# A change to a kernel

A Trainium2 kernel in Tile for eight cores. Each change is traced through the code before it is run; then its result is given, and at the end why.

## The inputs

From the reference program:

~~~python
kernel_name = 'mk_seq_postln_d1_jaxref_r8_14a54f'
~~~

The reference program's inputs, by name, type and shape, before any split over the cores:

~~~text
L0_attn_hidden_states: bfloat16 [2, 512, 512]
L0_attn_Wq: bfloat16 [512, 4096]
L0_attn_Wk: bfloat16 [512, 1024]
L0_attn_Wv: bfloat16 [512, 1024]
L0_attn_Wo: bfloat16 [4096, 512]
L0_ffn_W_base: bfloat16 [512, 512]
L0_ffn_b_base: bfloat16 [512]
L0_ffn_W_router: bfloat16 [8, 512]
L0_ffn_b_router: bfloat16 [8]
L0_ffn_lora_A: bfloat16 [8, 512, 16]
L0_ffn_lora_B: bfloat16 [8, 16, 512]
~~~

## The kernel

This version passes the check below.

~~~python
import concourse.bass as bass
import concourse.tile as tile
from concourse import mybir
from concourse.libnrt import PhysicalAddress, get_dma_mask_from_physical, logical_to_physical_core_id
BF = mybir.dt.bfloat16
F32 = mybir.dt.float32
ALU = mybir.AluOpType
ACT = mybir.ActivationFunctionType
AX = mybir.AxisListType
S, C, D = 512, 512, 128
SCALE = D ** -0.5
EPS = 1e-5
HG = ("core_b", "hbm")
def input_shard_spec():
    return {
        "L0_attn_hidden_states": ("core_a", None, None),
        "L0_attn_Wq": (None, HG),
        "L0_attn_Wk": (None, HG),
        "L0_attn_Wv": (None, HG),
        "L0_attn_Wo": (HG, None),
    }
ORDER = """
v.0 v.1 k.0 q.0.0 q.0.1 q.0.3 q.0.2 Q.0.3@D C.3 K.0@A V.0@A C.1 q.1.1 Q.0.2@A Q.0.0@D Q.0.1@D D.3 s.3.0.2
s.1.0.0 s.1.0.1 c.3.0.2 c.1.0.1 s.3.0.1 q.1.3 Q.1.1@A C.4 V.1@D s.2.0.0 e.1.0.1 s.2.0.2 m.1.0.1 e.3.0.2
c.1.0.0 c.2.0.0 s.3.0.0 c.3.0.1 e.1.0.0 s.2.0.1 e.2.0.0 s.0.0.0 Q.1.3@A c.3.0.0 q.1.2 c.2.0.2 Q.1.2@A a.1.0.0
e.2.0.2 c.0.0.0 q.1.0 e.3.0.1 k.1 a.1.0.1 n.1.0.0 c.2.0.1 Q.1.0@A e.3.0.0 s.3.0.3 n.1.0.1 c.3.0.3 v.2 K.1@A
s.3.1.3 e.2.0.1 v.3 s.1.1.1 V.2@A e.3.0.3 s.2.1.2 m.3.0.3 s.2.1.0 s.3.1.0 c.3.1.3 c.1.1.1 s.3.1.2 e.0.0.0
V.3@A e.1.1.1 t.1.0 c.2.1.0 a.3.0.0 e.2.1.0 c.3.1.2 m.2.0.2 n.3.0.0 a.3.0.1 o.1.0@A n.3.0.1 c.2.1.2 e.3.1.2
m.1.1.1 C.2 a.2.0.0 e.3.1.3 w.1.0 n.2.0.0 t.3.0 s.3.1.1 a.2.0.1 s.2.1.1 c.3.1.0 c.3.1.1 e.2.1.2 o.3.0@A
m.0.0.0 m.3.1.3 s.1.1.0 n.2.0.1 m.2.1.2 e.3.1.0 w.3.0 e.3.1.1 c.1.1.0 C.0 e.1.1.0 c.2.1.1 t.2.0 s.0.1.0
c.0.1.0 e.2.1.1 a.3.1.1 o.2.0@A a.3.1.0 a.1.1.0 a.2.1.1 e.0.1.0 a.2.1.0 m.0.1.0 n.3.1.1 n.3.1.0 a.1.1.1
n.2.1.1 n.2.1.0 t.3.1 n.1.1.0 w.2.0 o.3.1@A a.0.1.1 a.0.0.1 D.4 n.1.1.1 D.0 a.0.0.0 n.0.0.1 t.2.1 n.0.0.0
w.3.1 t.1.1 a.0.1.0 o.2.1@A w.2.1 p.3 o.1.1@A t.0.0 n.0.1.1 p.2 w.1.1 n.0.1.0 p.1 o.0.0@A x.3 l at.A.0 x.1 D.2
t.0.1 w.0.0 o.0.1@A w.0.1 x.2 at.A.2 L at.A.1 sel.A.0 sel.A.1 p.0 sel.A.2 b.3 D.1 b.2 r xt.A@A b.0 B.3@A R@A
bn.A B.2@D b.1 x.0 rz.A B.0@D rs.A B.1@D dg.A sp.A rh.A at.B.0 hT.A sel.B.0 y.A.0 xt.B@A y.A.1 gm.A ck res.A
hw.A lb.A rz.B rh.B bn.B y.B.0 rs.B fm dg.B b2.A r2.A sp.B hT.B n2.A y.B.1 res.B gm.B hw.B ff lb.B b2.B r2.B
n2.B fs sh.B sh.A
""".split()
def kernel(tc, ins, outs):
    nc = tc.nc
    x_d = ins["L0_attn_hidden_states"][0]
    out = outs[0]
    PSUM = bass.MemoryType.PSUM
    with (
        tc.tile_pool(name="const", bufs=1) as cp,
        tc.tile_pool(name="pt", bufs=20) as ptp,
        tc.tile_pool(name="work", bufs=2) as wp,
        tc.tile_pool(name="ps", bufs=8, space=PSUM) as psp,
    ):
        def bank(shape, dt=F32):
            return psp.tile(shape, dt, name="bank")
        def copy(eng, out, in_):
            if eng == "A":
                nc.scalar.copy(out=out, in_=in_)
            else:
                nc.vector.tensor_copy(out=out, in_=in_)
        def ctile(shape, dt, name):
            return cp.tile(shape, dt, name=name)
        ident = ctile([128, 128], BF, "ident")
        nc.gpsimd.memset(ident[:], 1.0)
        nc.gpsimd.affine_select(out=ident[:], in_=ident[:], pattern=[[-1, 128]], compare_op=ALU.is_equal,
                                fill=0.0, base=0, channel_multiplier=1)
        nc.scalar.preload_act_table_set("natural_log_exp_and_others")
        warm = ctile([128, 512], BF, "warm")
        nc.vector.memset(warm[:], 0.0)
        x_sb = ctile([128, 4, C], BF, "x_sb")
        x_r = x_d.rearrange("(t p) c -> p t c", p=128)
        wk = ctile([128, 4, 256], BF, "wk")
        wv = ctile([128, 4, 256], BF, "wv")
        wq = ctile([128, 4, 1024], BF, "wq")
        wq_r = ins["L0_attn_Wq"].rearrange("(t p) n -> p t n", p=128)
        for t in range(4):
            (nc.sync if t % 2 == 0 else nc.scalar).dma_start(out=x_sb[:, t:t + 1, :], in_=x_r[:, t:t + 1, :])
        ld = nc.sync.dma_start
        ld(out=wv[:], in_=ins["L0_attn_Wv"].rearrange("(t p) n -> p t n", p=128))
        ld(out=wk[:], in_=ins["L0_attn_Wk"].rearrange("(t p) n -> p t n", p=128))
        ld(out=wq[:, :, 0:256], in_=wq_r[:, :, 0:256])
        ld(out=wq[:, :, 256:512], in_=wq_r[:, :, 256:512])
        wb_n = ctile([128, 4, C], BF, "wb_n")
        ld(out=wb_n[:], in_=ins["L0_ffn_W_base"].rearrange("(t p) n -> p t n", p=128))
        ld(out=wq[:, :, 512:1024], in_=wq_r[:, :, 512:1024])
        wr_n = ctile([8, C], BF, "wr_n")
        ld(out=wr_n[:], in_=ins["L0_ffn_W_router"][:, :])
        lA = ctile([128, 4, 8, 16], BF, "lA")
        lA_d = ins["L0_ffn_lora_A"]
        for t in range(4):
            ld(out=lA[:, t], in_=lA_d[:, t * 128:(t + 1) * 128, :].rearrange("e p r -> p e r"))
        wo = ctile([128, 8, C], BF, "wo")
        ld(out=wo[:], in_=ins["L0_attn_Wo"].rearrange("(h p) n -> p h n", p=128))
        lB = ctile([128, C], BF, "lB")
        ld(out=lB[:], in_=ins["L0_ffn_lora_B"].rearrange("e r o -> (e r) o"))
        bb = ctile([128, C], BF, "bb")
        ld(out=bb[:], in_=ins["L0_ffn_b_base"][:].rearrange("(o n) -> o n", o=1).to_broadcast([128, C]))
        br = ctile([128, 8], BF, "br")
        ld(out=br[:], in_=ins["L0_ffn_b_router"][:].rearrange("(o n) -> o n", o=1).to_broadcast([128, 8]))
        avg = ctile([128, 128], BF, "avg")
        nc.vector.memset(avg[:], 1.0 / C)
        eps = ctile([128, 1], F32, "eps")
        nc.vector.memset(eps[:], EPS)
        sel = ctile([128, 224], BF, "sel")
        nc.gpsimd.memset(sel[:], 0.0)
        for k in range(4):
            nc.gpsimd.affine_select(out=sel[:, 96:128], in_=sel[:, 96:128], pattern=[[-64, 2], [-1, 16]],
                                    compare_op=ALU.not_equal, fill=1.0, base=-16 * k, channel_multiplier=1)
        v_sb = ctile([128, 4, 2, 129], BF, "v_sb")
        nc.vector.memset(v_sb[:, :, :, 128:129], 1.0)
        xT = ctile([128, 4, S], BF, "xT")
        kT = ctile([128, 2, S], BF, "kT")
        qT = ctile([128, 2, 4, 4, 128], BF, "qT")
        oT = ctile([128, 8, 4, 128], BF, "oT")
        o_all = ctile([128, 4, 8, 128], BF, "o_all")
        r_all = ctile([128, 4, 8], F32, "r_all")
        wbT = ctile([128, 4, C], BF, "wbT")
        wrT = ctile([128, 4, 8], BF, "wrT")
        invk = ctile([128, 8], F32, "invk")
        for j in range(8):
            nc.gpsimd.memset(invk[:, j:j + 1], 1.0 / (j + 1))
        zero8 = ctile([128, 8], F32, "zero8")
        nc.gpsimd.memset(zero8[:], 0.0)
        ones_c = ctile([128, 1], BF, "ones_c")
        nc.gpsimd.memset(ones_c[:], 1.0)
        parts = [ctile([128, C], BF, f"part{i}") for i in range(4)]
        recv = [ctile([128, C], BF, f"recv{i}") for i in range(4)]
        phases = {"A": [3, 2, 1], "B": [0]}
        pieces = {"A": [(0, 64), (64, 96)], "B": [(0, 32)]}
        gath = {f: [ctile([b - a, 8, C], BF, f"gath{f}{a}") for a, b in pieces[f]] for f in phases}
        for f in phases:
            for g in gath[f]:
                nc.gpsimd.memset(g[:], 0.0)
        flags = ctile([1, 32], BF, "flags")
        every = ctile([1, 8, 32], BF, "every")
        anybad = ctile([1, 1], mybir.dt.int32, "anybad")
        bad = ctile([128, 32], BF, "bad")
        P = {}
        ET = mybir.EngineType
        def x_trans(t):
            ps = bank([128, 4, 128], BF)
            for c in range(4):
                nc.tensor.transpose(ps[:, c], x_sb[:, t, c * 128:(c + 1) * 128], ident[:])
            copy("DA"[t % 2], xT[:, :, t * 128:(t + 1) * 128], ps[:])
        def v_mm(t):
            ps = P["v", t] = bank([128, 2, 128])
            for c in range(4):
                nc.tensor.matmul(ps[:], lhsT=xT[:, c, t * 128:(t + 1) * 128], rhs=wv[:, c, :], start=c == 0, stop=c == 3)
        def v_copy(t, eng):
            copy(eng, v_sb[:, t, :, 0:128], P["v", t][:])
        def k_mm(g):
            ps = P["k", g] = bank([128, S])
            for c in range(4):
                nc.tensor.matmul(ps[:], lhsT=wk[:, c, g * 128:(g + 1) * 128], rhs=xT[:, c, :], start=c == 0, stop=c == 3)
        def k_copy(g, eng):
            copy(eng, kT[:, g, :], P["k", g][:])
        def q_mm(g, h):
            ps = P["q", g, h] = bank([128, 4, 128])
            hh = g * 4 + h
            for c in range(4):
                nc.tensor.matmul(ps[:], lhsT=wq[:, c, hh * 128:(hh + 1) * 128], rhs=xT[:, c, :], start=c == 0, stop=c == 3)
        def q_copy(g, h, eng):
            copy(eng, qT[:, g, :, h, :], P["q", g, h][:])
        def s_mm(i, g, j):
            ps = P["s", i, g, j] = bank([128, 4, 128])
            nc.tensor.matmul(ps[:], lhsT=kT[:, g, j * 128:(j + 1) * 128], rhs=qT[:, g, i], start=True, stop=True)
        def s_clamp(i, g, j):
            ps = P["s", i, g, j]
            nc.vector.tensor_scalar(out=ps[:], in0=ps[:], scalar1=60.0 / SCALE, scalar2=-85.0 / SCALE, op0=ALU.min, op1=ALU.max)
        def s_exp(i, g, j):
            pt = P["p", i, g, j] = ptp.tile([128, 4, 128], BF, name="pt")
            nc.scalar.activation(out=pt[:], in_=P["s", i, g, j][:], func=ACT.Exp, scale=SCALE)
        def s_mask(i, g, j):
            pt = P["p", i, g, j]
            nc.gpsimd.affine_select(out=pt[:], in_=pt[:], pattern=[[0, 4], [1, 128]], compare_op=ALU.is_ge,
                                    fill=0.0, base=0, channel_multiplier=-1)
        def av_mm(i, g, p):
            av = P["a", i, g, p] = bank([128, 2, 129])
            for h in range(2):
                for j in range(i + 1):
                    nc.tensor.matmul(av[:, h], lhsT=P["p", i, g, j][:, p * 2 + h, :], rhs=v_sb[:, j, g, :], start=j == 0, stop=j == i)
        def av_norm(i, g, p):
            av, h = P["a", i, g, p], g * 4 + p * 2
            r = r_all[:, i, h:h + 2]
            nc.vector.reciprocal(out=r, in_=av[:, :, 128])
            nc.vector.tensor_tensor(out=o_all[:, i, h:h + 2, :], in0=av[:, :, 0:128],
                                    in1=r.unsqueeze(2).to_broadcast([128, 2, 128]), op=ALU.mult)
        def o_trans(i, g):
            ps = P["t", i, g] = bank([128, 4, 128], BF)
            for h in range(4):
                nc.tensor.transpose(ps[:, h], o_all[:, i, g * 4 + h, :], ident[:])
        def o_copy(i, g, eng):
            copy(eng, oT[:, g * 4:(g + 1) * 4, i, :], P["t", i, g][:])
        def wo_mm(i, half, src=oT):
            if half == 0:
                P["w", i] = bank([128, C])
            for h in range(half * 4, half * 4 + 4):
                nc.tensor.matmul(P["w", i][:], lhsT=src[:, h, i, :], rhs=wo[:, h, :], start=h == 0, stop=h == 7)
        def wo_part(i):
            nc.vector.scalar_tensor_tensor(out=parts[i][:], in0=x_sb[:, i, :], scalar=0.25, in1=P["w", i][:], op0=ALU.mult, op1=ALU.add)
        def wo_send(i):
            inc = cc.remote_dma_broadcast_einops(recv[i][:], parts[i][:], remote_sem=cc.sems[i], rearrange="R (S a) f -> S (R a) f")
            cc.wait_inc(cc.sems[i], inc, acquire=[recv[i][:]])
        def w_rows(o):
            return (wb_n[:, o], 128) if o < 4 else (wr_n[:], 8)
        def w_mean(o):
            w, n = w_rows(o)
            m = P["m", o] = ctile([128, 1], F32, f"wmean{o}")
            junk = wp.tile([128, C], BF, name="junk")
            nc.scalar.activation(out=junk[:n], in_=w, func=ACT.Copy, scale=1.0 / C, accum_out=m[:n])
        def w_center(o):
            w, n = w_rows(o)
            nc.vector.tensor_scalar(out=w, in0=w, scalar1=P["m", o][:n], scalar2=None, op0=ALU.subtract)
        def base_mm(o):
            ps = P["b", o] = bank([128, 4, 128], BF)
            for c in range(4):
                nc.tensor.transpose(ps[:, c], wb_n[:, o, c * 128:(c + 1) * 128], ident[:])
        def base_copy(o, eng):
            copy(eng, wbT[:, :, o * 128:(o + 1) * 128], P["b", o][:])
        def lora_mm():
            ps = P["l"] = bank([128, 128])
            for c in range(4):
                nc.tensor.matmul(ps[:], lhsT=avg[:], rhs=lA[:, c].rearrange("p e r -> p (e r)"), start=c == 0, stop=c == 3)
        def lora_center():
            lAv = lA[:].rearrange("p t e r -> p t (e r)")
            nc.vector.tensor_tensor(out=lAv, in0=lAv, in1=P["l"][:].unsqueeze(1).to_broadcast([128, 4, 128]), op=ALU.subtract)
        def router_mm():
            ps = P["r"] = bank([128, 4, 8], BF)
            for c in range(4):
                nc.tensor.transpose(ps[:, c], wr_n[:, c * 128:(c + 1) * 128], ident[0:8, 0:8])
        def router_copy(eng):
            copy(eng, wrT[:], P["r"][:])
        class Ffn:
            def __init__(self, f, qs, gath, sem):
                self.f, self.qs, self.gath, self.sem = f, qs, gath, sem
                self.T = 32 * len(qs)
            def sel_mm(self, s):
                if s == 0:
                    self.ps = bank([128, C])
                T, lo = self.T, 96 - 32 * s
                nc.tensor.matmul(self.ps[:T], lhsT=sel[:, lo:lo + T], rhs=recv[self.qs[s]][:], start=s == 0, stop=s == len(self.qs) - 1)
            def at_mm(self, s):
                if s == 0:
                    self.pt = bank([128, 4, 128])
                for c in range(4):
                    nc.tensor.matmul(self.pt[:, c, s * 32:s * 32 + 32], lhsT=recv[self.qs[s]][:, c * 128:(c + 1) * 128],
                                     rhs=sel[:, 96:128], start=True, stop=True)
            def xt_copy(self, eng):
                self.xt = wp.tile([128, 4, 128], BF, name="xt")
                copy(eng, self.xt[:, :, 0:self.T], self.pt[:, :, 0:self.T])
            def stats(self):
                T = self.T
                st = wp.tile([128, 6], F32, name="st")
                nc.vector.bn_stats(out=st[:T], in_=self.ps[:T])
                self.mv = mv = wp.tile([128, 2], F32, name="mv")
                nc.vector.bn_aggr(out=mv[:T], in_=st[:T])
            def rstd(self):
                T, mv = self.T, self.mv
                self.r3 = r3 = wp.tile([128, 4], F32, name="r3")
                nc.scalar.activation(out=r3[:T, 0:1], in_=mv[:T, 1:2], func=ACT.Ln, bias=eps[:T])
                nc.scalar.activation(out=r3[:T, 1:2], in_=r3[:T, 0:1], func=ACT.Exp, scale=-0.5)
                nc.scalar.activation(out=r3[:T, 2:3], in_=r3[:T, 0:1], func=ACT.Exp, scale=0.5)
            def diag(self):
                T, r3 = self.T, self.r3
                self.dg = dg = wp.tile([128, 128], BF, name="dg")
                nc.gpsimd.tensor_scalar(out=r3[:T, 3:4], in0=self.mv[:T, 1:2], scalar1=EPS, scalar2=EPS, op0=ALU.add, op1=ALU.mult)
                nc.gpsimd.tensor_scalar(out=dg[:T, :T], in0=ident[:T, :T], scalar1=r3[:T, 2:3], scalar2=None, op0=ALU.mult)
            def rz_mm(self):
                self.pz = pz = bank([128, 8])
                for c in range(4):
                    nc.tensor.matmul(pz[:self.T], lhsT=self.xt[:, c, 0:self.T], rhs=wrT[:, c, :], start=c == 0, stop=c == 3)
            def rh_mm(self):
                self.ph = ph = bank([128, 128])
                for c in range(4):
                    nc.tensor.matmul(ph[:, 0:self.T], lhsT=lA[:, c].rearrange("p e r -> p (e r)"), rhs=self.xt[:, c, 0:self.T], start=c == 0, stop=c == 3)
            def h_copy(self):
                self.hT = wp.tile([128, 128], F32, name="hT")
                nc.scalar.copy(out=self.hT[:, 0:self.T], in_=self.ph[:, 0:self.T])
            def sparse(self):
                T, pz = self.T, self.pz
                z = wp.tile([128, 8], F32, name="z")
                nc.vector.scalar_tensor_tensor(out=z[:T], in0=pz[:T], scalar=self.r3[:T, 1:2], in1=br[:T], op0=ALU.mult, op1=ALU.add)
                zs = wp.tile([128, 8], F32, name="zs")
                nc.vector.max(out=zs[:T], in_=z[:T])
                cum = wp.tile([128, 8], F32, name="cum")
                nc.vector.tensor_tensor_scan(out=cum[:T], data0=zs[:T], data1=zero8[:T], initial=-1.0, op0=ALU.add, op1=ALU.add)
                tau = wp.tile([128, 1], F32, name="tau")
                tj = wp.tile([128, 8], F32, name="tj")
                nc.vector.tensor_tensor_reduce(out=tj[:T], in0=cum[:T], in1=invk[:T], scale=1.0, scalar=-3.0e38,
                                               op0=ALU.mult, op1=ALU.max, accum_out=tau[:T])
                self.we = we = wp.tile([128, 8, 16], BF, name="we")
                nc.vector.tensor_scalar(out=we[:T], in0=z[:T].unsqueeze(2).to_broadcast([T, 8, 16]), scalar1=tau[:T], scalar2=0.0,
                                        op0=ALU.subtract, op1=ALU.max)
            def y_mm(self, half):
                if half == 0:
                    self.py = bank([128, C])
                for c in range(half * 2, half * 2 + 2):
                    nc.tensor.matmul(self.py[:self.T], lhsT=self.xt[:, c, 0:self.T], rhs=wbT[:, c, :], start=c == 0, stop=False)
            def resid_mm(self):
                T, xt, py = self.T, self.xt, self.py
                for c in range(4):
                    nc.tensor.matmul(py[:T, c * 128:(c + 1) * 128], lhsT=xt[:, c, 0:T], rhs=ident[:], start=False, stop=False)
                nc.tensor.matmul(py[:T], lhsT=self.dg[:T, :T], rhs=bb[:T], start=False, stop=False)
            def gate_mm(self):
                T = self.T
                self.pw = bank([128, 128])
                nc.tensor.matmul(self.pw[:, 0:T], lhsT=self.we[:T].rearrange("p e r -> p (e r)"), rhs=ident[:T, :T], start=True, stop=True)
            def gate(self):
                T = self.T
                self.hw = wp.tile([128, 128], BF, name="hw")
                nc.vector.tensor_tensor(out=self.hw[:, 0:T], in0=self.hT[:, 0:T], in1=self.pw[:, 0:T], op=ALU.mult)
            def lora_mm(self):
                nc.tensor.matmul(self.py[:self.T], lhsT=self.hw[:, 0:self.T], rhs=lB[:], start=False, stop=True)
            def stats2(self):
                T, py = self.T, self.py
                st = wp.tile([128, 6], F32, name="st")
                nc.vector.bn_stats(out=st[:T], in_=py[:T])
                self.mv2 = mv = wp.tile([128, 2], F32, name="mv2")
                nc.vector.bn_aggr(out=mv[:T], in_=st[:T])
            def rstd2(self):
                T = self.T
                self.rs = rs = wp.tile([128, 1], F32, name="rs")
                nc.scalar.activation(out=rs[:T], in_=self.mv2[:T, 1:2], func=ACT.Ln, bias=self.r3[:T, 3:4])
                nc.scalar.activation(out=rs[:T], in_=rs[:T], func=ACT.Exp, scale=-0.5)
            def norm2(self):
                T, mv, rs, py = self.T, self.mv2, self.rs, self.py
                self.yo = yo = wp.tile([128, C], BF, name="yo")
                nc.vector.tensor_scalar(out=yo[:T], in0=py[:T], scalar1=mv[:T, 0:1], scalar2=rs[:T], op0=ALU.subtract, op1=ALU.mult)
            def share(self):
                for arm in tc.SwitchCoreId([ET.Pool], n=256):
                    rank, node = arm.logical % 8, arm.node_id_4
                    phys = [logical_to_physical_core_id(arm.logical - rank + r, node) for r in range(8)]
                    masks = [get_dma_mask_from_physical(p, phys[0]) for p in phys]
                    root = PhysicalAddress.from_phys(phys[0], node_id=node)
                    for k, (a, b) in enumerate(pieces[self.f]):
                        cc.remote_dma(self.gath[k][:, rank, :], self.yo[a:b], remote_sem=cc.sems[self.sem + k], pid=root.pnc,
                                      routing_id=root.rid, dma_engine_mask=masks[rank])
                    if rank == 0:
                        for k, g in enumerate(self.gath):
                            cc.wait_inc(cc.sems[self.sem + k], sum(bin(m).count("1") for m in masks), acquire=[g[:]])
            def share_all(self):
                T, gath, yo = self.T, self.gath[0], self.yo
                inc = cc.remote_dma_broadcast_einops(gath[:], yo[:T], remote_sem=cc.sems[self.sem], repeat="R p f -> S p R f")
                cc.wait_inc(cc.sems[self.sem], inc, acquire=[gath[:]])
            def put(self, store):
                for k, (lo, hi) in enumerate(pieces[self.f]):
                    for s in range(lo // 32, hi // 32):
                        qi, p0 = self.qs[s], s * 32 - lo
                        for b in range(2):
                            store[b].dma_start(out=out[b, qi * 128:(qi + 1) * 128, :].rearrange("(r a) f -> a r f", r=8),
                                               in_=self.gath[k][p0 + b * 16:p0 + b * 16 + 16])
        def check_sums():
            rr = r_all[:].rearrange("p a b -> p (a b)")
            lim = ctile([128, 32], F32, "lim")
            nc.vector.tensor_scalar(out=lim[:], in0=rr, scalar1=1e-20, scalar2=1e20, op0=ALU.max, op1=ALU.min)
            nc.vector.tensor_tensor(out=bad[:], in0=lim[:], in1=rr, op=ALU.not_equal)
        def flag_mm():
            P["f"] = bank([1, 32])
            nc.tensor.matmul(P["f"][:], lhsT=ones_c[:], rhs=bad[:], start=True, stop=True)
        def flag_copy():
            nc.vector.tensor_copy(out=flags[:], in_=P["f"][:])
        def flag_send():
            inc = cc.remote_dma_broadcast_einops(every[:], flags[:], remote_sem=cc.sems[7], repeat="R p f -> S p R f")
            cc.wait_inc(cc.sems[7], inc, acquire=[every[:]])
        ffn = {f: Ffn(f, qs, gath[f], {"A": 4, "B": 6}[f]) for f, qs in phases.items()}
        steps = {
            "v": v_mm, "V": v_copy, "k": k_mm, "K": k_copy, "q": q_mm, "Q": q_copy,
            "s": s_mm, "c": s_clamp, "e": s_exp, "m": s_mask, "a": av_mm, "n": av_norm, "t": o_trans, "o": o_copy,
            "w": wo_mm, "p": wo_part, "x": wo_send,
            "C": w_mean, "D": w_center, "b": base_mm, "B": base_copy, "l": lora_mm, "L": lora_center, "r": router_mm, "R": router_copy,
            "ck": check_sums, "fm": flag_mm, "ff": flag_copy, "fs": flag_send,
        }
        for name, method in {"sel": "sel_mm", "at": "at_mm", "xt": "xt_copy", "bn": "stats", "rs": "rstd", "dg": "diag", "rz": "rz_mm",
                             "rh": "rh_mm", "hT": "h_copy", "sp": "sparse", "y": "y_mm", "res": "resid_mm", "gm": "gate_mm", "hw": "gate",
                             "lb": "lora_mm", "b2": "stats2", "r2": "rstd2", "n2": "norm2", "sh": "share"}.items():
            steps[name] = lambda f, *a, method=method: getattr(ffn[f], method)(*a)
        def step(token):
            token, _, eng = token.partition("@")
            name, *args = token.split(".")
            steps[name](*(int(a) if a.isdigit() else a for a in args), *([eng] if eng else []))
        with (
            tc.collective(replica_groups=[list(range(8))], shared_outs=[*(r[:] for r in recv), *(g[:] for f in phases for g in gath[f]), every[:]],
                          sems=8) as cc,
            tc.manual_schedule(engines={ET.PE, ET.Activation, ET.DVE, ET.Pool, ET.SP}),
        ):
            wps = bank([128, 512])
            for n in range(6):
                nc.tensor.matmul(wps[:], lhsT=warm[:, 0:128], rhs=warm[:], start=True, stop=True)
            for t in range(4):
                x_trans(t)
            for token in ORDER:
                step(token)
            nc.vector.tensor_reduce(out=anybad[:], in_=every[:], axis=AX.XY, op=ALU.max)
            for token in ORDER:
                if token[:2] == "sh":
                    ffn[token[3]].put((nc.sync, nc.scalar))
        flag = nc.values_load(anybad[0:1, 0:1], skip_runtime_bounds_check_because="only compared with 0")
        with tc.If(flag > 0, preferred_fallthrough_block=False):
            mask = ctile([128, 4, S], F32, "mask")
            nc.gpsimd.memset(mask[:], 0.0)
            nc.gpsimd.affine_select(out=mask[:], in_=mask[:], pattern=[[128, 4], [-1, S]], compare_op=ALU.is_ge,
                                    fill=-3.0e38, base=0, channel_multiplier=1)
            oT2 = ctile([128, 4, 8, 128], BF, "oT2")
            with tc.For_i(0, 4, 1) as i:
                for hh in range(8):
                    g, h = hh // 4, hh % 4
                    ps = bank([128, S])
                    nc.tensor.matmul(ps[:], lhsT=qT[:, g, bass.ds(i, 1), h, :], rhs=kT[:, g, :], start=True, stop=True)
                    sc = wp.tile([128, S], F32, name="sc")
                    nc.vector.tensor_tensor(out=sc[:], in0=ps[:], in1=mask[:, bass.ds(i, 1), :], op=ALU.add)
                    m = wp.tile([128, 4], F32, name="m")
                    nc.vector.reduce_max(out=m[:, 0:1], in_=sc[:], axis=AX.X)
                    nc.vector.tensor_scalar_mul(m[:, 1:2], m[:, 0:1], -SCALE)
                    p = wp.tile([128, S], BF, name="p")
                    nc.scalar.activation(out=p[:], in_=sc[:], func=ACT.Exp, scale=SCALE, bias=m[:, 1:2], accum_out=m[:, 2:3])
                    nc.vector.reciprocal(out=m[:, 3:4], in_=m[:, 2:3])
                    pp = bank([128, 4, 128], BF)
                    for j in range(4):
                        nc.tensor.transpose(pp[:, j], p[:, j * 128:(j + 1) * 128], ident[:])
                    pT = ptp.tile([128, 4, 128], BF, name="pt")
                    nc.scalar.copy(out=pT[:], in_=pp[:])
                    av = bank([128, 128])
                    for j in range(4):
                        nc.tensor.matmul(av[:], lhsT=pT[:, j], rhs=v_sb[:, j, g, 0:128], start=j == 0, stop=j == 3)
                    o = wp.tile([128, 128], BF, name="o_fb")
                    nc.vector.tensor_scalar_mul(o[:], av[:], m[:, 3:4])
                    po = bank([128, 128], BF)
                    nc.tensor.transpose(po[:], o[:], ident[:])
                    nc.vector.tensor_copy(out=oT2[:, bass.ds(i, 1), hh, :], in_=po[:])
            gath2 = ctile([128, 8, C], BF, "gath2")
            pieces["F"] = [(0, 128)]
            with tc.collective(replica_groups=[list(range(8))], shared_outs=[*(r[:] for r in recv), gath2[:]], sems=5) as cc:
                ffn["F"] = Ffn("F", [3, 2, 1, 0], [gath2], 4)
                for i in range(4):
                    for half in range(2):
                        wo_mm(i, half, oT2[:].rearrange("p i h q -> p h i q"))
                    wo_part(i)
                    wo_send(i)
                for token in ("sel.F.0 sel.F.1 sel.F.2 sel.F.3 at.F.0 at.F.1 at.F.2 at.F.3 xt.F@A bn.F rs.F dg.F rz.F rh.F hT.F sp.F "
                              "y.F.0 y.F.1 res.F gm.F hw.F lb.F b2.F r2.F n2.F").split():
                    step(token)
                ffn["F"].share_all()
                ffn["F"].put((nc.gpsimd, nc.gpsimd))
~~~

## The check

Each version is built for the chip and then run in the instruction-level simulator with its race detector on. The run must end, and the outputs must be finite and agree with the reference within bounds. A version can fail by a data race, a semaphore race, a deadlock, NaN or inf, wrong values, a read of memory that it has not written, or a refusal by the build. The simulator fills memory that was never written with NaN and refuses most reads of bytes that still belong to an earlier tile. Tile gives a tile its slot at its first write; tiles of one tag take their slots in the order in which the code first writes them, while other ready work may be reordered; a deadlock over slots is found when the kernel is built.

## Change 1, to the kernel above

~~~diff
--- before.py
+++ after.py
@@ -11,6 +11,7 @@
 SCALE = D ** -0.5
 EPS = 1e-5
 HG = ("core_b", "hbm")
+ALL = ("core_a", "core_b", "hbm")
 def input_shard_spec():
     return {
         "L0_attn_hidden_states": ("core_a", None, None),
@@ -18,23 +19,25 @@
         "L0_attn_Wk": (None, HG),
         "L0_attn_Wv": (None, HG),
         "L0_attn_Wo": (HG, None),
+        "L0_ffn_W_base": (ALL, None),
+        "L0_ffn_W_router": (ALL, None),
+        "L0_ffn_lora_A": (ALL, None, None),
     }
 ORDER = """
-v.0 v.1 k.0 q.0.0 q.0.1 q.0.3 q.0.2 Q.0.3@D C.3 K.0@A V.0@A C.1 q.1.1 Q.0.2@A Q.0.0@D Q.0.1@D D.3 s.3.0.2
-s.1.0.0 s.1.0.1 c.3.0.2 c.1.0.1 s.3.0.1 q.1.3 Q.1.1@A C.4 V.1@D s.2.0.0 e.1.0.1 s.2.0.2 m.1.0.1 e.3.0.2
-c.1.0.0 c.2.0.0 s.3.0.0 c.3.0.1 e.1.0.0 s.2.0.1 e.2.0.0 s.0.0.0 Q.1.3@A c.3.0.0 q.1.2 c.2.0.2 Q.1.2@A a.1.0.0
-e.2.0.2 c.0.0.0 q.1.0 e.3.0.1 k.1 a.1.0.1 n.1.0.0 c.2.0.1 Q.1.0@A e.3.0.0 s.3.0.3 n.1.0.1 c.3.0.3 v.2 K.1@A
-s.3.1.3 e.2.0.1 v.3 s.1.1.1 V.2@A e.3.0.3 s.2.1.2 m.3.0.3 s.2.1.0 s.3.1.0 c.3.1.3 c.1.1.1 s.3.1.2 e.0.0.0
-V.3@A e.1.1.1 t.1.0 c.2.1.0 a.3.0.0 e.2.1.0 c.3.1.2 m.2.0.2 n.3.0.0 a.3.0.1 o.1.0@A n.3.0.1 c.2.1.2 e.3.1.2
-m.1.1.1 C.2 a.2.0.0 e.3.1.3 w.1.0 n.2.0.0 t.3.0 s.3.1.1 a.2.0.1 s.2.1.1 c.3.1.0 c.3.1.1 e.2.1.2 o.3.0@A
-m.0.0.0 m.3.1.3 s.1.1.0 n.2.0.1 m.2.1.2 e.3.1.0 w.3.0 e.3.1.1 c.1.1.0 C.0 e.1.1.0 c.2.1.1 t.2.0 s.0.1.0
-c.0.1.0 e.2.1.1 a.3.1.1 o.2.0@A a.3.1.0 a.1.1.0 a.2.1.1 e.0.1.0 a.2.1.0 m.0.1.0 n.3.1.1 n.3.1.0 a.1.1.1
-n.2.1.1 n.2.1.0 t.3.1 n.1.1.0 w.2.0 o.3.1@A a.0.1.1 a.0.0.1 D.4 n.1.1.1 D.0 a.0.0.0 n.0.0.1 t.2.1 n.0.0.0
-w.3.1 t.1.1 a.0.1.0 o.2.1@A w.2.1 p.3 o.1.1@A t.0.0 n.0.1.1 p.2 w.1.1 n.0.1.0 p.1 o.0.0@A x.3 l at.A.0 x.1 D.2
-t.0.1 w.0.0 o.0.1@A w.0.1 x.2 at.A.2 L at.A.1 sel.A.0 sel.A.1 p.0 sel.A.2 b.3 D.1 b.2 r xt.A@A b.0 B.3@A R@A
-bn.A B.2@D b.1 x.0 rz.A B.0@D rs.A B.1@D dg.A sp.A rh.A at.B.0 hT.A sel.B.0 y.A.0 xt.B@A y.A.1 gm.A ck res.A
-hw.A lb.A rz.B rh.B bn.B y.B.0 rs.B fm dg.B b2.A r2.A sp.B hT.B n2.A y.B.1 res.B gm.B hw.B ff lb.B b2.B r2.B
-n2.B fs sh.B sh.A
+C v.0 v.1 k.0 q.0.1 V.0@D q.0.2 q.0.0 K.0@D Q.0.2@D Q.0.1@A V.1@A Q.0.0@A q.0.3 Q.0.3@D q.1.3 s.1.0.1 c.1.0.1
+s.3.0.3 c.3.0.3 s.1.0.0 s.3.0.2 e.1.0.1 s.3.0.0 D s.2.0.2 s.3.0.1 q.1.1 Q.1.3@A c.3.0.0 m.1.0.1 e.3.0.3
+s.0.0.0 e.3.0.0 Q.1.1@A c.1.0.0 e.1.0.0 s.2.0.1 q.1.0 a.1.0.1 c.2.0.2 q.1.2 e.2.0.2 s.2.0.0 c.2.0.1 e.2.0.1
+c.0.0.0 e.0.0.0 c.3.0.2 k.1 n.1.0.1 e.3.0.2 Q.1.2@A m.3.0.3 c.2.0.0 Q.1.0@A c.3.0.1 l a.1.0.0 v.3 K.1@A
+e.3.0.1 s.0.1.0 s.2.1.0 L v.2 V.3@A n.1.0.0 c.0.1.0 V.2@A e.0.1.0 e.2.0.0 b c.2.1.0 B@A s.3.1.3 c.3.1.3
+s.1.1.1 s.2.1.2 t.1.0 a.3.0.0 e.2.1.0 c.2.1.2 m.2.0.2 a.3.0.1 s.3.1.0 e.3.1.3 e.2.1.2 n.3.0.0 n.3.0.1 s.3.1.2
+m.0.0.0 m.0.1.0 c.3.1.0 s.3.1.1 s.1.1.0 g t.3.0 o.1.0@A c.1.1.1 a.2.0.1 o.3.0@A a.2.0.0 w.1.0 c.3.1.2 n.2.0.1
+e.1.1.1 c.3.1.1 e.3.1.2 a.0.0.1 s.2.1.1 c.2.1.1 e.3.1.0 e.3.1.1 c.1.1.0 n.2.0.0 m.2.1.2 w.3.0 e.2.1.1 m.3.1.3
+m.1.1.1 a.0.1.1 a.3.1.0 a.3.1.1 t.2.0 n.3.1.0 e.1.1.0 a.2.1.1 a.2.1.0 o.2.0@A n.3.1.1 a.1.1.1 t.3.1 o.3.1@A
+n.0.1.1 n.2.1.1 w.2.0 a.0.1.0 a.1.1.0 n.2.1.0 n.1.1.1 a.0.0.0 t.2.1 n.0.1.0 w.3.1 n.1.1.0 n.0.0.1 o.2.1@A
+t.0.1 o.0.1@A p.3 x.3 n.0.0.0 t.1.1 w.2.1 o.1.1@A t.0.0 w.1.1 ck p.2 o.0.0@A x.2 w.0.0 sel.A.0 w.0.1 sel.A.1
+p.1 p.0 x.1 sel.A.2 at.A.0 at.A.1 bn.A gi x.0 at.A.2 fm ff xt.A@A rh.A rz.A y.A.0 rs.A sp.A y.A.1 sel.B.0
+at.B.0 gm.A hT.A fs hw.A dg.A res.A bn.B xt.B@A lb.A rh.B rs.B b2.A dg.B y.B.0 rz.B y.B.1 r2.A sp.B gm.B res.B
+hT.B n2.A sh.A hw.B lb.B b2.B r2.B n2.B sh.B
 """.split()
 def kernel(tc, ins, outs):
     nc = tc.nc
@@ -76,15 +79,12 @@
         ld(out=wk[:], in_=ins["L0_attn_Wk"].rearrange("(t p) n -> p t n", p=128))
         ld(out=wq[:, :, 0:256], in_=wq_r[:, :, 0:256])
         ld(out=wq[:, :, 256:512], in_=wq_r[:, :, 256:512])
-        wb_n = ctile([128, 4, C], BF, "wb_n")
-        ld(out=wb_n[:], in_=ins["L0_ffn_W_base"].rearrange("(t p) n -> p t n", p=128))
         ld(out=wq[:, :, 512:1024], in_=wq_r[:, :, 512:1024])
-        wr_n = ctile([8, C], BF, "wr_n")
-        ld(out=wr_n[:], in_=ins["L0_ffn_W_router"][:, :])
-        lA = ctile([128, 4, 8, 16], BF, "lA")
-        lA_d = ins["L0_ffn_lora_A"]
-        for t in range(4):
-            ld(out=lA[:, t], in_=lA_d[:, t * 128:(t + 1) * 128, :].rearrange("e p r -> p e r"))
+        wn = ctile([65, C], BF, "wn")
+        ld(out=wn[0:64], in_=ins["L0_ffn_W_base"][:, :])
+        ld(out=wn[64:65], in_=ins["L0_ffn_W_router"][:, :])
+        lA = ctile([128, 4, 16], BF, "lA")
+        ld(out=lA[:], in_=ins["L0_ffn_lora_A"].rearrange("e (t p) r -> p (e t) r", p=128))
         wo = ctile([128, 8, C], BF, "wo")
         ld(out=wo[:], in_=ins["L0_attn_Wo"].rearrange("(h p) n -> p h n", p=128))
         lB = ctile([128, C], BF, "lB")
@@ -110,8 +110,9 @@
         oT = ctile([128, 8, 4, 128], BF, "oT")
         o_all = ctile([128, 4, 8, 128], BF, "o_all")
         r_all = ctile([128, 4, 8], F32, "r_all")
-        wbT = ctile([128, 4, C], BF, "wbT")
-        wrT = ctile([128, 4, 8], BF, "wrT")
+        pay = ctile([128, 324], BF, "pay")
+        fw = ctile([128, 8, 324], BF, "fw")
+        wmean = ctile([65, 1], F32, "wmean")
         invk = ctile([128, 8], F32, "invk")
         for j in range(8):
             nc.gpsimd.memset(invk[:, j:j + 1], 1.0 / (j + 1))
@@ -197,35 +198,37 @@
         def wo_send(i):
             inc = cc.remote_dma_broadcast_einops(recv[i][:], parts[i][:], remote_sem=cc.sems[i], rearrange="R (S a) f -> S (R a) f")
             cc.wait_inc(cc.sems[i], inc, acquire=[recv[i][:]])
-        def w_rows(o):
-            return (wb_n[:, o], 128) if o < 4 else (wr_n[:], 8)
-        def w_mean(o):
-            w, n = w_rows(o)
-            m = P["m", o] = ctile([128, 1], F32, f"wmean{o}")
-            junk = wp.tile([128, C], BF, name="junk")
-            nc.scalar.activation(out=junk[:n], in_=w, func=ACT.Copy, scale=1.0 / C, accum_out=m[:n])
-        def w_center(o):
-            w, n = w_rows(o)
-            nc.vector.tensor_scalar(out=w, in0=w, scalar1=P["m", o][:n], scalar2=None, op0=ALU.subtract)
-        def base_mm(o):
-            ps = P["b", o] = bank([128, 4, 128], BF)
-            for c in range(4):
-                nc.tensor.transpose(ps[:, c], wb_n[:, o, c * 128:(c + 1) * 128], ident[:])
-        def base_copy(o, eng):
-            copy(eng, wbT[:, :, o * 128:(o + 1) * 128], P["b", o][:])
-        def lora_mm():
-            ps = P["l"] = bank([128, 128])
-            for c in range(4):
-                nc.tensor.matmul(ps[:], lhsT=avg[:], rhs=lA[:, c].rearrange("p e r -> p (e r)"), start=c == 0, stop=c == 3)
+        def w_mean():
+            junk = wp.tile([65, C], BF, name="junk")
+            nc.scalar.activation(out=junk[:], in_=wn[:], func=ACT.Copy, scale=1.0 / C, accum_out=wmean[:])
+        def w_center():
+            nc.vector.tensor_scalar(out=wn[:], in0=wn[:], scalar1=wmean[:], scalar2=None, op0=ALU.subtract)
+        def w_trans():
+            P["b"] = bank([128, 4, 66], BF)
+            for c in range(4):
+                nc.tensor.transpose(P["b"][:, c, 0:65], wn[:, c * 128:(c + 1) * 128], ident[0:65, 0:65])
+        def w_copy(eng):
+            copy(eng, pay[:, 0:260].rearrange("p (c o) -> p c o", c=4), P["b"][:, :, 0:65])
+        def lora_mean():
+            P["l"] = bank([128, 16])
+            for c in range(4):
+                nc.tensor.matmul(P["l"][:], lhsT=avg[:], rhs=lA[:, c], start=c == 0, stop=c == 3)
         def lora_center():
-            lAv = lA[:].rearrange("p t e r -> p t (e r)")
-            nc.vector.tensor_tensor(out=lAv, in0=lAv, in1=P["l"][:].unsqueeze(1).to_broadcast([128, 4, 128]), op=ALU.subtract)
-        def router_mm():
-            ps = P["r"] = bank([128, 4, 8], BF)
-            for c in range(4):
-                nc.tensor.transpose(ps[:, c], wr_n[:, c * 128:(c + 1) * 128], ident[0:8, 0:8])
-        def router_copy(eng):
-            copy(eng, wrT[:], P["r"][:])
+            nc.vector.tensor_tensor(out=pay[:, 260:324].rearrange("p (t r) -> p t r", t=4), in0=lA[:],
+                                    in1=P["l"][:].unsqueeze(1).to_broadcast([128, 4, 16]), op=ALU.subtract)
+        def w_send():
+            inc = cc.remote_dma_broadcast_einops(fw[:], pay[:], remote_sem=cc.sems[8], repeat="R p f -> S p R f")
+            cc.wait_inc(cc.sems[8], inc, acquire=[fw[:]])
+        def base(c):
+            return fw[:, :, c * 65:c * 65 + 64]
+        def router(c):
+            return fw[:, :, c * 65 + 64]
+        def lora(c):
+            return fw[:, :, 260 + c * 16:276 + c * 16]
+        def w_resid():
+            for c in range(4):
+                blk = fw[:, 2 * c:2 * c + 2, c * 65:c * 65 + 64]
+                nc.gpsimd.tensor_tensor(out=blk, in0=blk, in1=ident[:].rearrange("p (a o) -> p a o", a=2), op=ALU.add)
         class Ffn:
             def __init__(self, f, qs, gath, sem):
                 self.f, self.qs, self.gath, self.sem = f, qs, gath, sem
@@ -235,6 +238,10 @@
                     self.ps = bank([128, C])
                 T, lo = self.T, 96 - 32 * s
                 nc.tensor.matmul(self.ps[:T], lhsT=sel[:, lo:lo + T], rhs=recv[self.qs[s]][:], start=s == 0, stop=s == len(self.qs) - 1)
+            def back_mm(self):
+                self.ps = bank([128, C])
+                for c in range(4):
+                    nc.tensor.matmul(self.ps[:self.T, c * 128:(c + 1) * 128], lhsT=self.xt[:, c, 0:self.T], rhs=ident[:], start=True, stop=True)
             def at_mm(self, s):
                 if s == 0:
                     self.pt = bank([128, 4, 128])
@@ -264,11 +271,11 @@
             def rz_mm(self):
                 self.pz = pz = bank([128, 8])
                 for c in range(4):
-                    nc.tensor.matmul(pz[:self.T], lhsT=self.xt[:, c, 0:self.T], rhs=wrT[:, c, :], start=c == 0, stop=c == 3)
+                    nc.tensor.matmul(pz[:self.T], lhsT=self.xt[:, c, 0:self.T], rhs=router(c), start=c == 0, stop=c == 3)
             def rh_mm(self):
                 self.ph = ph = bank([128, 128])
                 for c in range(4):
-                    nc.tensor.matmul(ph[:, 0:self.T], lhsT=lA[:, c].rearrange("p e r -> p (e r)"), rhs=self.xt[:, c, 0:self.T], start=c == 0, stop=c == 3)
+                    nc.tensor.matmul(ph[:, 0:self.T], lhsT=lora(c), rhs=self.xt[:, c, 0:self.T], start=c == 0, stop=c == 3)
             def h_copy(self):
                 self.hT = wp.tile([128, 128], F32, name="hT")
                 nc.scalar.copy(out=self.hT[:, 0:self.T], in_=self.ph[:, 0:self.T])
@@ -291,12 +298,10 @@
                 if half == 0:
                     self.py = bank([128, C])
                 for c in range(half * 2, half * 2 + 2):
-                    nc.tensor.matmul(self.py[:self.T], lhsT=self.xt[:, c, 0:self.T], rhs=wbT[:, c, :], start=c == 0, stop=False)
-            def resid_mm(self):
-                T, xt, py = self.T, self.xt, self.py
-                for c in range(4):
-                    nc.tensor.matmul(py[:T, c * 128:(c + 1) * 128], lhsT=xt[:, c, 0:T], rhs=ident[:], start=False, stop=False)
-                nc.tensor.matmul(py[:T], lhsT=self.dg[:T, :T], rhs=bb[:T], start=False, stop=False)
+                    nc.tensor.matmul(self.py[:self.T], lhsT=self.xt[:, c, 0:self.T], rhs=base(c), start=c == 0, stop=False)
+            def bias_mm(self):
+                T = self.T
+                nc.tensor.matmul(self.py[:T], lhsT=self.dg[:T, :T], rhs=bb[:T], start=False, stop=False)
             def gate_mm(self):
                 T = self.T
                 self.pw = bank([128, 128])
@@ -363,11 +368,11 @@
             "v": v_mm, "V": v_copy, "k": k_mm, "K": k_copy, "q": q_mm, "Q": q_copy,
             "s": s_mm, "c": s_clamp, "e": s_exp, "m": s_mask, "a": av_mm, "n": av_norm, "t": o_trans, "o": o_copy,
             "w": wo_mm, "p": wo_part, "x": wo_send,
-            "C": w_mean, "D": w_center, "b": base_mm, "B": base_copy, "l": lora_mm, "L": lora_center, "r": router_mm, "R": router_copy,
+            "C": w_mean, "D": w_center, "b": w_trans, "B": w_copy, "l": lora_mean, "L": lora_center, "g": w_send, "gi": w_resid,
             "ck": check_sums, "fm": flag_mm, "ff": flag_copy, "fs": flag_send,
         }
         for name, method in {"sel": "sel_mm", "at": "at_mm", "xt": "xt_copy", "bn": "stats", "rs": "rstd", "dg": "diag", "rz": "rz_mm",
-                             "rh": "rh_mm", "hT": "h_copy", "sp": "sparse", "y": "y_mm", "res": "resid_mm", "gm": "gate_mm", "hw": "gate",
+                             "rh": "rh_mm", "hT": "h_copy", "sp": "sparse", "y": "y_mm", "res": "bias_mm", "bk": "back_mm", "gm": "gate_mm", "hw": "gate",
                              "lb": "lora_mm", "b2": "stats2", "r2": "rstd2", "n2": "norm2", "sh": "share"}.items():
             steps[name] = lambda f, *a, method=method: getattr(ffn[f], method)(*a)
         def step(token):
@@ -375,8 +380,8 @@
             name, *args = token.split(".")
             steps[name](*(int(a) if a.isdigit() else a for a in args), *([eng] if eng else []))
         with (
-            tc.collective(replica_groups=[list(range(8))], shared_outs=[*(r[:] for r in recv), *(g[:] for f in phases for g in gath[f]), every[:]],
-                          sems=8) as cc,
+            tc.collective(replica_groups=[list(range(8))], shared_outs=[*(r[:] for r in recv), *(g[:] for f in phases for g in gath[f]), every[:], fw[:]],
+                          sems=9) as cc,
             tc.manual_schedule(engines={ET.PE, ET.Activation, ET.DVE, ET.Pool, ET.SP}),
         ):
             wps = bank([128, 512])
~~~

### Trace

1. The diff, in order.
   - `ALL` and three spec lines shard `W_base`, `W_router` and `lora_A` eight ways on their first axis.
   - `ORDER` is rewritten. New tokens are `C D b B l L g gi`; the per-chunk `C.n`, `b.n`, `r`, `R` go, and `sh.A` now precedes `sh.B`.
   - Loads: `wn [65,C]` replaces `wb_n` and `wr_n`; `lA` shrinks to `[128,4,16]`.
   - Tiles: `pay [128,324]`, `fw [128,8,324]` and `wmean` replace `wbT` and `wrT`.
   - Functions: `w_mean`, `w_center`, `w_trans`, `w_copy`, `lora_mean`, `lora_center`, `w_send` (sem 8) and `w_resid` (Pool).
   - `Ffn`: `back_mm` is added, `rz/rh/y` read `fw`, and `resid_mm` becomes `bias_mm`.
   - The collective gains `fw` and `sems=9`.

2. Shard shapes. `W_base` is 512 rows, so 512/8 = 64 rows fill `wn[0:64]`. The router has 8 rows, so one fills `wn[64:65]`. `lora_A` has 8 experts, so one per core, and `"e (t p) r -> p (e t) r"` gives 128 × 4 × 16. With e = 1 the merged axis has four entries, matching `lA`. All 65 partitions of `wn` are written by the two loads before `C` reads them.

3. Is the order of ranks in `fw` the order of the shards? `sel` has `pattern=[[-64, 2], [-1, 16]]` with base -16k, so partition 64b+16k+a folds into row 16b+a. Rank is therefore 4b+k with `core_a` major. `ALL` also lists `core_a` first, then the `HG` pair. The order inside the pair never mattered before, since heads are summed; now it decides columns. The printed lines do not define the mesh; listing the axes from major to minor agrees with the rank.

4. The transposes write `P["b"][:, c, 0:65]` of a bf16 bank with pitch 66. The Trainium skill's PSUM page says a 2-byte PE transpose writes word pairs, and an odd count zeroes the half-word after the last element. Pitch 66 × 2 = 132 bytes, so chunks start at bytes 0, 132, 264, 396, each 4-aligned. The zero lands in column 65, the pad, not in the next chunk. `w_copy` reads only `0:65`, so the pad never matters. The total of 528 bytes fits one bank, and `ident[0:65, 0:65]` matches the 65 input partitions.

5. Is `pay` whole before `g`? `B` writes columns 0:260 as 4 × 65; `L` writes 260:324 as 4 × 16. `ORDER` has `l … L … b … B@A … g`, with `C` and `D` before `b`. All 324 columns are written, and nothing writes `pay` again while the broadcast reads it.

6. The broadcast. `w_send` uses `repeat="R p f -> S p R f"` into `[128,8,324]`, with an increment returned by the call and one wait on `cc.sems[8]`. Indices in use are 0–3 (recv), 4 and 5 (A pieces), 6 (B), 7 (flags), 8 (weights), so `sems=9` covers them and sem 8 has one user. `fw` is in `shared_outs`, and no local instruction touches it before the receive. The acquire names `fw[:]`, so `gi` and the later matmuls are behind the arrival.

7. Could the waits cycle across cores? `gi` on Pool sits before `x.0`, so Pool's `x.0` can be held until every core's `g` arrives. `g` needs local loads, `C D b B l L` and earlier Pool masks, none of which needs a receive. Likewise PE takes `sel.A.0` before `w.0.1`; it needs every core's `x.3`, which stands earlier everywhere. `sh.A` before `sh.B` adds only the root's wait for A before B's sends; other cores issue A first too. No cycle appears.

8. Layout of the reads. `base(c)` at c = 0 is columns 0:64 across 8 ranks, giving 512 outputs R*64+o; at c = 3 it is 195:259. `router(c)` takes 64, 129, 194, 259: eight elements. `lora(c)` takes 260:276 up to 308:324, as stationary `[128,8,16]`, 128 columns in e, r order, matching `lB`'s `(e r)`. This weight is strided in two free dimensions, where the old view merged. The skill's SBUF page allows later dims as element steps along a partition, and dim 0 steps one row here. A bf16 start at an odd element such as 65 is a multiple of 2 bytes.

9. Does folding the identity give the removed residual? `w_resid` adds `ident[p, a*64+o]` to rank 2c+a, column o. For c = 1, a = 1, p = 64+o: output (3)*64+o = 192+o, input 128+64+o = 192+o. Equal; c = 0 and c = 3 agree likewise. Each diagonal is added once, in place on Pool, with SBUF operands only. Rounding 1+w to bf16 costs at most about 0.004 relative on the residual, near the output's own bf16 rounding. `gi` precedes `y.A.0`, and `res.F` in the fallback reuses the folded `fw`, consistent there too. The bias matmul remains between `y` and `lb`.

10. PSUM slots: do eight banks suffice? Live banks are counted along `ORDER`. After `Q.0.3@D`: 0. Then `q.1.3 s.1.0.1 s.3.0.3 s.1.0.0 s.3.0.2` gives 5, `e.1.0.1` 4, `s.3.0.0 s.2.0.2 s.3.0.1 q.1.1` 8, `Q.1.3` 7. `q.1.2` reaches 8, `e.2.0.2` 7, `s.2.0.0` 8, `e.2.0.1` 7. After `e.2.0.0` only `s.2.1.0` lives; `b` 2, `B` 1. Middle: `a.2.0.0` makes 7, `w.1.0` 8, `n.2.0.1` 7. `t.2.0` 8, `n.3.1.0 e.1.1.0` 6, `a.2.1.1 a.2.1.0` 8, `o.2.0` 7, `n.3.1.1` 6, `a.1.1.1 t.3.1` 8. `a.1.1.0` 8, two norms 6, `a.0.0.0 t.2.1` 8, `n.0.1.0` 7. The tail stays below 6. The peak is exactly 8 and a release always comes first.

11. Producer order in the new `ORDER`. All ten score tiles per group have `c` before `e`; masks `m.i.g.i` for all eight diagonals precede their `a` tokens (`m.3.1.3`, `m.1.1.1` stand before `a.0.1.1`). `t.0.0` follows `n.0.0.1` and `n.0.0.0`; `ck` follows the last norm. `dg.A` precedes `res.A` and `r2.A`, and `dg.B` precedes `r2.B`, so `r3[:,3:4]` is written. `sp` follows both `rs` and `rz` for A and for B. `bk` is never called.

12. Space falls: 10304 bytes per partition leave and about 6988 arrive, plus a same-width `junk`.

13. Weighing: no step met a fault. The riskiest access is the gathered `fw` read through `base(c)` and the two-dimensional `lora(c)`; `acquire=[fw[:]]` and `gi` before `y.A.0` close its order, while rank order and the builder's acceptance of that weight view leave some doubt. The forecast is a pass.

Verdict before the run: it passes the check (chance of passing: 77 in 100).

### Result

The version was refused by the build.

~~~text
AssertionError: matmul: the stationary operand (lhsT) lowers to [[2592, 128], [324, 8], [1, 16]], which must be a [K, M] pattern with exactly one free dimension (got 3 dims including the partition dim); slice or rearrange lhsT so its free dims merge (the compiler back end: "RHS AP can only have one free dimension")
~~~

## Trying a fix

Step 8 of the trace met this operand and let it pass: `lora(c)` slices 16 columns from each rank of `fw`. The message's 2592 is 8 × 324, one row; 324 is the rank pitch and 16 the slice, so `[324, 8], [1, 16]` cannot merge. The change's `lhsT=lora(c)` in `rh_mm` set this off. A repair can supply the same 128 columns in e, r order at one step, after arrival. `gi` precedes `rh.A`, so its loop can pack them.

~~~diff
--- before.py
+++ after.py
@@ -113,4 +113,5 @@
         pay = ctile([128, 324], BF, "pay")
         fw = ctile([128, 8, 324], BF, "fw")
+        lF = ctile([128, 4, 8, 16], BF, "lF")
         wmean = ctile([65, 1], F32, "wmean")
         invk = ctile([128, 8], F32, "invk")
@@ -225,7 +226,8 @@
             return fw[:, :, c * 65 + 64]
         def lora(c):
-            return fw[:, :, 260 + c * 16:276 + c * 16]
+            return lF[:, c].rearrange("p e r -> p (e r)")
         def w_resid():
             for c in range(4):
+                nc.gpsimd.tensor_copy(out=lF[:, c], in_=fw[:, :, 260 + c * 16:276 + c * 16])
                 blk = fw[:, 2 * c:2 * c + 2, c * 65:c * 65 + 64]
                 nc.gpsimd.tensor_tensor(out=blk, in0=blk, in1=ident[:].rearrange("p (a o) -> p a o", a=2), op=ALU.add)
~~~

`lF[:, c]` is contiguous, so the weight has one free dimension of 128, and `rh.A`, `rh.B` and `rh.F` all follow the packing. The copies keep bf16 and wait for `fw` as `gi` did; `lF` adds 1024 bytes per partition, less than was freed, and no PSUM slot. The first refusal stopped the build before `rz.A` and `y.A.0`, so the strided moving operands, the rank order and the rounding of the folded identity remain unproven. Chance of passing: 80 in 100.

The patched version passed the check.

The build now accepts `lhsT=lora(c)` and the check passes; the patched version was not run on a chip. The patch cures the fault. The moving operands `base(c)` and `router(c)`, the rank order and the folded identity passed in the same run. The price is 1024 bytes per partition for `lF` and four Pool copies in `gi`, which stand before `x.0` and which `rh_mm` now waits for. The printed code shows no other place to mend.

## Why change 1 failed

The deciding rule is in the message itself: a matmul's stationary operand may have exactly one free dimension. Two free dims that both count more than one merge only when the outer step equals the inner count times the inner step. Before the change `lA[:, c].rearrange("p e r -> p (e r)")` read `[128, 4, 8, 16]`, where the experts lay side by side, so the rule was met.

On a chip. The build refuses this version, so no program exists and nothing reaches a chip.

The trace in hindsight. Step 8 went wrong. It saw that the weight "is strided in two free dimensions, where the old view merged", then let it through on the SBUF page's rule for operands in general, that later dims are element steps. That the stationary operand shares this freedom with the moving one went unchecked. The removed `rearrange("p e r -> p (e r)")` in `rh_mm` was the sign: every stationary view in the kernel before the change has a single free dim after merging. Step 13 named this view as a doubt but still forecast a pass.

Step 7 is false in speaking of "the root's wait for A before B's sends": `cc.wait_inc` as used here declares the count and holds no engine, and later users of the acquired buffers wait. Its conclusion of no cycle is unaffected. Step 9 is false in naming `res.F` as a reader of the folded `fw`: `res` now calls `bias_mm`, which reads only `dg` and `bb`, and in the fallback it is `y.F.0` and `y.F.1` that read the folded blocks through `base(c)`. Its conclusion stands, and the patched version passed with the fold. Step 1 lists `l` and `L` as new tokens, but the old `ORDER` already had both. Step 12's 10304 leaves out the five small `wmean` tiles, which changes nothing.

To carry over. When a change moves a matmul's `lhsT` into a gathered or packed buffer, write out its lowered [step, count] list and check that the free dims merge into one. A legal pattern for `rhs` does not show that `lhsT` accepts it.
